# A change to a kernel

A Trainium2 kernel in raw Bass. Each change is traced through the code before it is run; then its result is given, and at the end why.

## The inputs

The reference program's inputs, by name, type and shape:

~~~text
x: float32 [1250, 512]
src: int32 [40000]
dst: int32 [40000]
edge_weight: float32 [40000]
L0_gnn_W_self: float32 [512, 512]
L0_gnn_W_neigh: float32 [512, 512]
L0_gnn_bias: float32 [512]
L0_gnn_gamma: float32 [512]
L0_gnn_beta: float32 [512]
L0_mix_Wq: float32 [512, 512]
L0_mix_bq: float32 [512]
L0_mix_Wk: float32 [512, 512]
L0_mix_bk: float32 [512]
L0_mix_Wv: float32 [512, 512]
L0_mix_bv: float32 [512]
L0_mix_Wo: float32 [512, 512]
L0_mix_bo: float32 [512]
L0_mix_W1: float32 [512, 256]
L0_mix_b1: float32 [256]
L0_mix_W2: float32 [256, 512]
L0_mix_b2: float32 [512]
L0_mix_g1: float32 [512]
L0_mix_be1: float32 [512]
L0_mix_g2: float32 [512]
L0_mix_be2: float32 [512]
L0_ffn_Wg: float32 [512, 16]
L0_ffn_bg: float32 [16]
L0_ffn_We: float32 [16, 512, 512]
L0_ffn_be: float32 [16, 512]
L1_gnn_W_conv: float32 [512, 128]
L1_gnn_b_conv: float32 [128]
L1_gnn_W_lin: float32 [128, 512]
L1_gnn_b_lin: float32 [512]
L1_mix_Wq: float32 [512, 512]
L1_mix_bq: float32 [512]
L1_mix_Wk: float32 [512, 512]
L1_mix_bk: float32 [512]
L1_mix_Wv: float32 [512, 512]
L1_mix_bv: float32 [512]
L1_mix_Wo: float32 [512, 512]
L1_mix_bo: float32 [512]
L1_mix_temperature: float32 [1]
L1_ffn_ln_g: float32 [512]
L1_ffn_ln_b: float32 [512]
L1_ffn_w_r: float32 [8, 512]
L1_ffn_b_r: float32 [8]
L1_ffn_W1: float32 [8, 512, 2048]
L1_ffn_b1: float32 [8, 2048]
L1_ffn_W2: float32 [8, 2048, 512]
L1_ffn_b2: float32 [8, 512]
~~~

## The kernel

This version passes the check below. Parts that the changes do not touch are left out, as marked.

~~~python
import math
from contextlib import ExitStack, contextmanager
import concourse.bass as bass
from concourse import mybir
ALU = mybir.AluOpType
ACT = mybir.ActivationFunctionType
F32 = mybir.dt.float32
F32R = mybir.dt.float32r
I32 = mybir.dt.int32
U32 = mybir.dt.uint32
BF16 = mybir.dt.bfloat16
AX_X = mybir.AxisListType.X
P = 128
D = 512
KD = D // P
NODES = 1250
NT = 125
T = NODES // NT
# ... lines 19 to 23 left out
BUCKET = 32
NB = -(-NODES // BUCKET)
# ... lines 26 to 31 left out
DST = NB * BUCKET
# ... lines 33 to 38 left out
EXPERTS = 8
DFF = 2048
GCN = 128
SLOT_TILES = (2 * NODES + EXPERTS * (P - 1)) // P
class Steps:
    def __init__(self, engine, semaphore):
        self.engine, self.semaphore = engine, semaphore
        self.before, self.done, self.round, self.per_round = 0, 0, None, 0
# ... lines 47 to 50 left out
    def step(self, instruction):
        instruction.then_inc(self.semaphore, 1)
        self.done += 1
    def settle(self):
        self.engine.wait_ge(self.semaphore, self.count())
    def link(self, instruction):
        self.step(instruction)
        self.settle()
    @contextmanager
    def rounds(self, n, per_round):
        self.before, self.done = self.before + self.done, 0
# ... lines 62 to 65 left out
        self.before, self.done, self.round = self.before + n * per_round, 0, None
def staggered(steps, per_round, first, second, third, n=T, ways=2):
# ... lines 68 to 98 left out
def column(a, t):
    return a[0:NT, t:t + 1] if isinstance(t, int) else a[0:NT, bass.ds(t, 1)]
# ... lines 101 to 104 left out
class Memory:
# ... lines 106 to 117 left out
    def clear(self):
        first = self.numbers[0]
        for i, number in enumerate(self.numbers):
            if i + 1 == len(self.numbers) or self.numbers[i + 1] != number + 1:
                self.nc.gpsimd.sem_clear(range(first, number + 1))
                first = self.numbers[min(i + 1, len(self.numbers) - 1)]
# ... lines 124 to 164 left out
class Positions:
# ... lines 166 to 170 left out
        self.chosen = flat[:, 2 * half:2 * half + NB * SECTION].rearrange("p (j b e) -> p j b e", j=BANKS, b=NB)
# ... lines 172 to 180 left out
        self.before, self.ones = m.sb("before_h", [P, P], BF16), m.sb("ones_h", [P, P], BF16)
# ... lines 182 to 186 left out
        self.groups, self.groups_i, self.first, self.last = (
            m.sb("groups", [NB, 1]), m.sb("groups_i", [NB, 1], I32), m.sb("first", [NB, 1]), m.sb("last", [NB, 1]))
# ... lines 189 to 207 left out
    def constants(self, nc, pool, g):
        s = self.s
        nc.gpsimd.memset(self.fill, -1.0).then_inc(s["made"], 1)
        nc.gpsimd.memset(self.ones[:], 1.0).then_inc(s["made"], 1)
        nc.gpsimd.memset(g.ones[:], 1.0).then_inc(s["made"], 1)
# ... lines 213 to 219 left out
        nc.gpsimd.memset(g.ident[:], 0.0).then_inc(s["made"], 1)
# ... lines 221 to 259 left out
    def bases(self, nc, dve, c, g):
# ... lines 261 to 274 left out
        v.tensor_tensor(self.base_h[:, 0, :], self.base, self.base_h[:, 1, :], ALU.subtract).then_inc(s["base_made"], 1)
# ... lines 276 to 305 left out
    def count(self, pe, g):
# ... lines 307 to 313 left out
        pe.matmul(self.ps_first, g.before[0:NB, 0:NB], self.groups[:], start=True, stop=True).then_inc(s["offset"], 1)
        pe.wait_ge(s["past_made"], 1)
        pe.matmul(self.ps_table, g.ones[0:NB, 0:1], self.past, start=True, stop=True).then_inc(s["tabled"], 1)
# ... lines 317 to 328 left out
        self.ones, self.ident = m.sb("ones", [P, P]), m.sb("ident", [P, P])
        self.before, self.iota = m.sb("before", [P, P]), m.sb("iota", [P, ONE_HOT])
        self.slots, self.gates = m.sb("slots", [P, 2, T], U32), m.sb("gates", [P, 2, T])
        self.from_slots, self.in_last = m.sb("from_slots", [P, 2, T], U32), m.sb("in_last", [P, T])
        self.dinv = m.sb("dinv", [P, T])
# ... lines 334 to 360 left out
def flow_attention(nc, A, g, arena):
    with ExitStack() as stack:
# ... lines 363 to 375 left out
        after = Cut(arena[:, 2 * T * DST + T * D:])
# ... lines 377 to 385 left out
        banks = m.psum("banks", [P, 8, D])
# ... lines 387 to 401 left out
        def _(sp):
# ... lines 403 to 413 left out
            sp.dma_start(g.slot_rows.rearrange("(n p) d -> p n d", p=P),
                         positions.zeros[:].unsqueeze(1).broadcast_to([P, g.slot_tiles, D])).then_inc(positions.s["zeroed"], 16)
            sp.dma_start(g.slot_out.rearrange("(n p) d -> p n d", p=P),
                         positions.zeros[:].unsqueeze(1).broadcast_to([P, SLOT_TILES + 1, D])).then_inc(positions.s["zeroed"], 16)
# ... lines 418 to 436 left out
        def _(dve):
# ... lines 438 to 480 left out
            dve.wait_ge(s["q_ready"], T)
            dve.wait_ge(s["k_ready"], T)
# ... lines 483 to 549 left out
        def _(act):
# ... lines 551 to 553 left out
            def copy_turned(done, ready, used, t, u):
                act.wait_ge(done, t + 3)
# ... lines 556 to 587 left out
            def gelu(t, u):
                act.wait_ge(s["h_done"], t + 3)
                act.wait_ge(s["f_done"], t + 1)
                nc.scalar.activation(hidden[:, u, 0, :], ps_a[:, 0:NT], ACT.Gelu, bias=b1[:, 0:1]).then_inc(s["h_ready"], 1)
                nc.scalar.activation(hidden[:, u, 1, :], ps_b[:, 0:NT], ACT.Gelu, bias=b1[:, 1:2]).then_inc(s["h_ready"], 1)
# ... lines 593 to 596 left out
        def _(pe):
            for n in ("turned_out", "v_done", "scaled_used", "w_used", "d_turned", "d_done", "f_turned", "h_done", "f_done"):
                pe.sem_inc(s[n], 2)
            pe.sem_inc(s["q_out"], 1)
            pe.sem_inc(s["k_out"], 1)
            pe.sem_inc(s["v_out"], 1)
            pe.sem_inc(s["d_out"], 1)
            pe.sem_inc(s["f_out"], 1)
            pe.sem_inc(s["h_ready"], 2)
# ... lines 606 to 608 left out
            ones = g.ones[0:NT, :]
            def turn(ready, done, source):
                def f(t, u):
# ... lines 612 to 615 left out
                    last.then_inc(done, 1)
# ... lines 617 to 626 left out
            def add_sums(t, u):
                pe.wait_ge(s["q_ready"], t + 1)
                pe.matmul(ps_q, ones, tile(q, t), start=is_tile(t, 0), stop=is_tile(t, T - 1))
                pe.wait_ge(s["k_ready"], t + 1)
# ... lines 631 to 656 left out
            def add_scaled(t, u):
# ... lines 658 to 661 left out
                if is_tile(t, T - 1):
                    pe.wait_ge(s["scaled_used"], T + 2)
                    pe.sem_inc(s["sums2_done"], 1)
# ... lines 665 to 668 left out
            def products(t, u):
# ... lines 670 to 676 left out
                if is_tile(t, T - 1):
                    pe.wait_ge(s["w_used"], T + 2)
                    pe.sem_inc(s["kv_done"], 1)
# ... lines 680 to 693 left out
            def ff_up(t, u):
                pe.wait_ge(s["f_ready"], t + 1)
                pe.wait_ge(s["h_ready"], t * 2 + 2)
# ... lines 697 to 701 left out
            def ff_down(t, u):
                pe.wait_ge(s["h_ready"], t * 2 + 4)
# ... lines 704 to 708 left out
            pe.wait_ge(s["h_ready"], T * 2 + 2)
            for t in range(SIDE[1], T):
                side(t)
def adjacency(nc, A, g, x, arena):
    BUFS = 4
    POOL_LOW = 1
    with ExitStack() as stack:
# ... lines 716 to 723 left out
        loaded, columns_made, rows_made, scaled, low_scaled, used, added, chain, arrived = (m.sem(n) for n in (
# ... lines 725 to 731 left out
        def over_columns(t, n, f):
            s = t * CHUNKS + (CHUNKS - n)
            part = edges[:, s:s + n, f] if isinstance(s, int) else edges[:, bass.ds(s, n), f]
            return part.unsqueeze(2).broadcast_to([P, n, P])
        @block.sync
        def _(sp):
# ... lines 738 to 740 left out
            late = 2 * T * DST + T * D
# ... lines 742 to 746 left out
        def _(pool):
            pool.wait_ge(loaded, 16)
            def build_rows(t, u):
# ... lines 750 to 752 left out
                last.then_inc(rows_made, 1)
# ... lines 754 to 759 left out
        def _(dve):
# ... lines 761 to 769 left out
            def add(t, u):
                at = dve.value_load(g.group_offset[0:1, t:t + 1] if isinstance(t, int)
                                    else g.group_offset[0:1, bass.ds(t, 1)], min_val=0, max_val=DST - BUCKET)
                dve.wait_ge(used, t + (BUFS + 1))
                dve.wait_ge(added, t + BUFS)
                part = totals[:, :, :, bass.ds(at, BUCKET)]
# ... lines 776 to 778 left out
            for b in range(T):
                own = weights[0:NT, b, b * NT:(b + 1) * NT]
                last = v.tensor_tensor(own, own, g.ident[0:NT, 0:NT], ALU.add)
# ... lines 782 to 784 left out
        def _(act):
            act.wait_ge(loaded, 16)
            def scale(t, u):
                act.wait_ge(rows_made, t + 1)
# ... lines 789 to 796 left out
        def _(pe):
            pe.sem_inc(used, BUFS)
            pe.sem_inc(added, BUFS)
            def product(t, u):
                pe.wait_ge(columns_made, t + 1)
                pe.wait_ge(added, t + 1)
                pe.wait_ge(rows_made, t + 1)
# ... lines 804 to 816 left out
class Experts:
    def __init__(self, nc, A, stack, arena):
# ... lines 819 to 821 left out
        self.b1, self.turned = m.sb("b1", [P, EXPERTS * FT]), m.sb("turned", [P, KD, P])
        self.ends, self.low_end = m.sb("ends", [P, EXPERTS], I32), m.sb("low_end", [P, 1], I32)
# ... lines 824 to 827 left out
    def load(self, sp, e, u):
        up, down = (w[e] if isinstance(e, int) else w[bass.ds(e, 1)].squeeze(0) for w in (self.up, self.down))
# ... lines 830 to 834 left out
ROOT_SEED = float(0x5F3759DF)
# ... lines 836 to 843 left out
class Scalars:
    def __init__(self, m, name):
        self.stats, self.both = m.sb(name + "_stats", [P, 2, 6]), m.sb(name + "_both", [P, T, 2])
# ... lines 847 to 870 left out
    def take_twice(self, v, c, x, t):
        self.moments(v, c, x, t)
        c.step(v.tensor_scalar(self.value[0:NT, 0:1], self.both[0:NT, t, 1:2], LN_EPS, None, ALU.add))
        c.link(v.tensor_scalar(self.value[0:NT, 1:2], self.both[0:NT, t, 1:2], 1.0 + LN_EPS, LN_EPS * LN_EPS, ALU.mult, ALU.add))
        inverse_square_root(v, c, self.roots[0:NT, t, :], self.value[0:NT, :], self.half_i[0:NT, :], self.y[0:NT, :], self.off[0:NT, :])
    def lifted(self, v, t):
        return v.tensor_scalar(column(self.lift, t), self.mean(t), -1.0, self.rstd(t), ALU.mult, ALU.mult)
# ... lines 878 to 885 left out
def scatter_rows(nc, g, choices):
    for i in choices:
        n, t = divmod(i, T)
        nc.gpsimd.indirect_dma_start(
            g.slot_rows, bass.IndirectOffsetOnAxis(ap=g.slots[0:NT, n, t:t + 1], axis=0),
# ... lines 891 to 893 left out
        last = nc.scalar.activation(out[:, k, :], turned[:, k, :], ACT.Identity, bias=x.ln_b[:, k:k + 1], scale=x.ln_g[:, k:k + 1])
    return last
def nodes(nc, A, g, x, arena, weights, counts, h):
    with ExitStack() as stack:
        m = Memory(nc, stack, "no_")
        def at(first, *shape):
            size = math.prod(shape)
            part = arena[:, first:first + size]
# ... lines 902 to 904 left out
        late = 2 * T * DST + T * D
        expert, gamma = at(late, KD, D), at(late, D)
        gate_w, gate_t = at(late + 2 * D, D), at(late + 3 * D, KD, EXPERTS_0)
        early = T * DST
# ... lines 909 to 911 left out
        sums = m.sb("sums", [P, 2 * DST])
        in_sum = sums[:].rearrange("p (m n) -> p m n", m=2)
        conv = sums[:, 0:T * GCN].rearrange("p (t n) -> p t n", t=T)
        agg_t = sums[:, T * GCN:T * GCN + NODES]
# ... lines 916 to 922 stand in the diff
        be = x.turned[:].rearrange("p k n -> p (k n)")
        in_degree, degree, positive, guess, root_y, root_off = (
            m.sb(n, [P, T]) for n in ("in_degree", "degree", "positive", "guess", "root_y", "root_off"))
        half_i = m.sb("half_i", [P, T], I32)
# ... lines 927 to 933 left out
        logits, equal, place, chosen, slot, _, *pick = small
        router, router_b = m.sb("router", [P, KD, EXPERTS]), m.sb("router_b", [P, EXPERTS])
        top = [m.sb("top_a", [P, T]), m.sb("top_b", [P, T])]
        least, odds = m.sb("least", [P, T]), m.sb("odds", [P, T])
        first_low, chosen_slot, gate_of = guess, (root_y, root_off), (degree, in_degree)
        in_tiles, ends, first_slot = (m.sb(n, [P, EXPERTS]) for n in ("in_tiles", "ends", "first_slot"))
        spare, last_tile = sums[:, 1200:1200 + 2 * T].rearrange("p (n t) -> p n t", n=2), total
        in_tiles_i, tile_expert = m.sb("in_tiles_i", [P, EXPERTS], I32), m.sb("tile_expert", [P, SLOT_TILES])
        n1 = Scalars(m, "n1")
        whole, shift = m.sb("whole", [P, T]), m.sb("shift", [P, T])
        banks = m.psum("banks", [P, 8, D])
# ... lines 945 to 952 stand in the diff
        block = stack.enter_context(nc.Block())
        def turn_bank(key):
            return banks[:, 4 + TURN[key] % 2, :]
        def y_bank(t):
            return banks[0:NT, (0, 7)[t % 2], :]
        @block.sync
        def _(sp):
# ... lines 960 to 968 left out
            load_matrix(sp, w_conv, A["L1_gnn_W_conv"], s["qkv_in"])
            for buffer, name in ((bq, "mix_bq"), (bk, "mix_bk"), (bv, "mix_bv"), (b_lin, "gnn_b_lin"), (bo, "mix_bo")):
                load_row(sp, buffer, A["L1_" + name], s["qkv_in"])
# ... lines 972 to 978 stand in the diff
                sp.dma_start(buffer[:], A["L1_ffn_" + name].rearrange("(k p) -> p k", p=P),
                             allow_slow_non_contiguous=True).then_inc(s["rest_in"], 16)
            sp.wait_ge(s["agg_done"], len(spans))
            x.load(sp, 0, 0)
            sp.wait_ge(s["rows_made"], T)
            sp.wait_ge(s["out_done"], T)
# ... lines 985 to 987 left out
        def _(pool):
            total = in_sum[r, 0, MID:]
# ... lines 990 to 994 left out
            total = in_sum[r, 1, :]
# ... lines 996 to 1006 left out
            pool.wait_ge(s["slots_ready"], 1)
            scatter_rows(nc, g, range(EARLY))
        @block.scalar
        def _(act):
            def evacuate(key, to, bank):
                n = TURN[key]
                act.wait_ge(s["turned_out"], n + 1)
                nc.scalar.copy(to, bank).then_inc(s["moved_out"], 1)
            evacuate(("gate_w", 0), gate_t, turn_bank(("gate_w", 0))[:, 0:KD * EXPERTS_0].rearrange("p (k e) -> p k e", k=KD))
            def ec_normal(t):
# ... lines 1017 to 1019 left out
                nc.scalar.activation(normed[r, t % 2, :], tile(g.x, t), ACT.Identity, bias=column(n1.lift, t),
# ... lines 1021 to 1029 left out
            act.wait_ge(s["dinv_spread"], 1)
            for i, span in enumerate(spans):
                nc.scalar.copy(agg_t[:, span], banks[:, 1 + i, 0:span.stop - span.start]).then_inc(s["dinv_moved"], 1)
# ... lines 1033 to 1041 left out
            act.wait_ge(s["comp_in"], 1)
            nc.scalar.activation(alloc[r], alloc[r], ACT.Sigmoid).then_inc(s["comp_ready"], 1)
            nc.scalar.activation(comp[r], comp[r], ACT.Exp).then_inc(s["comp_ready"], 1)
            def value_out(t):
                if t >= 2:
                    act.wait_ge(s["out_done"], t - 1)
                evacuate(("value", t), turned[:, t % 2, :], turn_bank(("value", t))[:, 0:KD * NT])
            def row_out(t):
                if t >= 2:
                    act.wait_ge(s["logits_done"], t - 1)
# ... lines 1052 to 1054 left out
            def lift(t):
                act.wait_ge(s["h_ready"], t + 1)
                nc.scalar.activation(tile(g.xn, t), tile(g.x, t), ACT.Identity, bias=column(shift, t),
                                     scale=n1.second(t)).then_inc(s["rows_made"], 1)
                nc.scalar.activation(tile(g.x, t), tile(g.x, t), ACT.Identity, bias=column(n1.lift, t),
                                     scale=column(whole, t)).then_inc(s["lifted"], 1)
# ... lines 1061 to 1068 left out
            act.wait_ge(s["odds_in"], 1)
            nc.scalar.activation(odds[r, :], odds[r, :], ACT.Exp).then_inc(s["odds2_ready"], 1)
            act.wait_ge(s["first_turned"], 1)
            turned_in(nc, x.turned, banks[:, 3, :].rearrange("p (k n) -> p k n", k=KD), x)
        @block.vector
        def _(dve):
            v = nc.vector
            c = Steps(dve, s["chain"])
            v.reduce_sum(in_sum[r, 0, 0:MID], counts[r, :, 0:MID].rearrange("p b n -> p n b"), AX_X).then_inc(s["summed"], 1)
            def degrees_in(i):
                part = in_degree[r, i * HALF_T:(i + 1) * HALF_T]
                dve.wait_ge(s["degrees"], i + 1)
                c.link(v.tensor_scalar(part, banks[r, (6, 3)[i], i * HALF_T:(i + 1) * HALF_T], 1.0, None, ALU.max))
# ... lines 1082 to 1084 left out
            def combine(t):
                dve.wait_ge(s["product_done"], t + 1)
                v.scalar_tensor_tensor(tile(g.x, t), banks[r, t % 3, :], column(in_degree, t), tile(g.x, t),
                                       ALU.mult, ALU.add).then_inc(s["taken"], 1)
                dve.wait_ge(s["taken"], t + 1)
                n1.take(v, c, tile(g.x, t), t)
                c.link(v.scalar_tensor_tensor(tile(g.x, t), tile(g.x, t), n1.mean(t), gamma[r], ALU.subtract, ALU.mult))
                c.link(v.scalar_tensor_tensor(tile(g.x, t), tile(g.x, t), n1.rstd(t), tile(h, t), ALU.mult, ALU.add))
                n1.take(v, c, tile(g.x, t), t)
# ... lines 1094 to 1101 stand in the diff
                c.link(v.tensor_tensor(g.dinv[r, :], guess[r, :], positive[r, :], ALU.mult))
            for t in range(T):
# ... lines 1104 to 1111 stand in the diff
            c.link(v.scalar_tensor_tensor(logit[:], logit[:], 1.0 / NODES, gate_b[:], ALU.mult, ALU.add))
            v.tensor_scalar(spread, g.ones[er, :], logit[:, 0:1], None, ALU.mult).then_inc(s["logits"], 1)
            dve.wait_ge(s["scored"], 1)
            scores = banks[:, 6, 0:EXPERTS_0]
# ... lines 1116 to 1121 stand in the diff
            c.link(v.tensor_scalar(top0[:], top0[:], total[:, 0:1], None, ALU.mult))
            dve.wait_ge(s["tail_in"], 16 * 5)
            c.link(v.reciprocal(temperature[:], temperature[:]))
            dve.wait_ge(s["qkv_in"], 16 * 10)
            v.tensor_scalar(conv_spread, g.ones[:], b_conv[:, 0:1], None, ALU.mult).then_inc(s["spread_ready"], 1)
            c.link(v.tensor_tensor(b_lin, b_lin, bo, ALU.add))
# ... lines 1128 to 1134 stand in the diff
                dve.wait_ge(s["y_taken"], t + 1)
                c.link(v.scalar_tensor_tensor(tile(g.x, t), both[r, :], top0[r, 0:1], tile(g.x, t), ALU.mult, ALU.add))
                n1.take(v, c, tile(g.x, t), t)
                if t >= 2:
                    dve.wait_ge(s["turned_out"], TURN["ln", t - 2] + 1)
                    dve.wait_ge(s["pooled"], 2 * t - 3)
                v.tensor_scalar(normed[r, t % 2, :], tile(g.x, t), n1.mean(t), n1.rstd(t), ALU.subtract,
                                ALU.mult).then_inc(s["ln_ready"], 1)
            def add_biases(t):
                for name, bank, bias, to in (("q", 1, bq, qw[r, t % 2, :]), ("k", 2, bk, kw[r, t % 2, :]),
                                             ("v", 3, bv, tile(g.xn, t))):
                    dve.wait_ge(s[name + "_done"], t + 1)
                    v.tensor_tensor(to, banks[r, bank, :], bias[r], ALU.add).then_inc(s[name + "_out"], 1)
                dve.wait_ge(s["conv_done"], t + 1)
                v.tensor_scalar(conv[r, t, :], banks[r, 6, 0:GCN], column(g.dinv, t), None, ALU.mult).then_inc(s["conv_out"], 1)
            def dots(t):
                u = t % 2
                dve.wait_ge(s["q_ready"], t + 1)
                c.step(v.reduce_sum(tile(q_sum, t), heads(qw[r, u, :]), AX_X))
                dve.wait_ge(s["k_ready"], t + 1)
                c.step(v.reduce_sum(tile(k_sum, t), heads(kw[r, u, :]), AX_X))
# ... lines 1156 to 1164 left out
            dve.wait_ge(s["dinv_moved"], len(spans))
            def aggregated(i):
                dve.wait_ge(s["agg_done"], i + 1)
                span = spans[i]
                v.tensor_tensor(agg_t[:, span], agg_t[:, span], banks[:, 1 + i, 0:span.stop - span.start],
                                ALU.mult).then_inc(s["agg_out"], 1)
# ... lines 1171 to 1182 left out
            v.tensor_tensor(comp[r], comp[r], comp[r], ALU.subtract).then_inc(s["comp_in"], 1)
            dve.wait_ge(s["comp_ready"], 2)
            c.link(v.reciprocal(tmp[r], comp[r]))
            c.link(v.tensor_tensor(comp[r], comp[r], tmp[r], ALU.mult))
            c.link(v.scalar_tensor_tensor(scale[r], comp[r], float(D), qk[r], ALU.mult, ALU.mult))
            c.link(v.tensor_tensor(scale[r], scale[r], sink[r], ALU.mult))
            c.link(v.tensor_tensor(scale[r], scale[r], alloc[r], ALU.mult))
            def value(t):
                if t >= 2:
                    dve.wait_ge(s["turned_out"], TURN["value", t - 2] + 1)
                v.tensor_tensor(heads(scaled[r, t % 2, :]), heads(tile(g.xn, t)), over_head(tile(scale, t)),
                                ALU.mult).then_inc(s["value_ready"], 1)
            def out(t):
                dve.wait_ge(s["out_done"], t + 1)
                dve.wait_ge(s["pooled"], 2 * t + 2)
                v.tensor_tensor(tile(g.x, t), tile(g.x, t), y_bank(t), ALU.add).then_inc(s["out_taken"], 1)
                dve.wait_ge(s["out_taken"], t + 1)
                n1.take_twice(v, c, tile(g.x, t), t)
                c.step(n1.lifted(v, t))
                c.step(v.tensor_scalar(column(whole, t), n1.rstd(t), 1.0, None, ALU.add))
                c.link(v.tensor_scalar(column(shift, t), n1.mean(t), -1.0, n1.second(t), ALU.mult, ALU.mult))
                dve.sem_inc(s["h_ready"], 1)
# ... lines 1205 to 1207 left out
            for i in range(len(spans)):
                aggregated(i)
            for t in range(T):
# ... lines 1211 to 1217 stand in the diff
                                   router_b[r, :].unsqueeze(1).broadcast_to(all_), ALU.add))
            numbers = g.iota[r, 0:EXPERTS].unsqueeze(1).broadcast_to(all_)
            for n in range(2):
                c.link(v.tensor_reduce(top[n][r, :], logits[r], AX_X, ALU.max))
                c.link(v.tensor_tensor(equal[r], logits[r], top[n][r, :].unsqueeze(2).broadcast_to(all_), ALU.is_equal))
                c.link(v.scalar_tensor_tensor(place[r], equal[r], -float(EXPERTS), numbers, ALU.mult, ALU.add))
                c.link(v.tensor_reduce(least[r, :], place[r], AX_X, ALU.min))
                c.link(v.tensor_tensor(pick[n][r], place[r], least[r, :].unsqueeze(2).broadcast_to(all_), ALU.is_equal))
                if n == 0:
# ... lines 1227 to 1237 stand in the diff
            c.link(v.tensor_tensor_scan(ends[:], g.ones[:, 0:EXPERTS], in_tiles[:], 0.0, ALU.mult, ALU.add))
# ... lines 1239 to 1246 stand in the diff
            for n, which in enumerate((ALU.min, ALU.max)):
                v.tensor_tensor(g.slots[r, n, :], chosen_slot[0][r, :], chosen_slot[1][r, :], which).then_inc(s["slots_ready"], 1)
            c.link(v.tensor_tensor(least[r, :], chosen_slot[0][r, :], chosen_slot[1][r, :], ALU.min))
            for t in range(T):
                v.tensor_scalar(marks[r, t, :], g.iota[r, 0:P], column(least, t), None, ALU.is_equal).then_inc(s["marked"], 1)
            c.link(v.tensor_tensor(first_low[r, :], chosen_slot[0][r, :], chosen_slot[1][r, :], ALU.is_lt))
            tiles = [P, SLOT_TILES, EXPERTS]
            c.link(v.tensor_tensor(past, ends[:].unsqueeze(1).broadcast_to(tiles),
                                   g.iota[:, 0:SLOT_TILES].unsqueeze(2).broadcast_to(tiles), ALU.is_le))
            c.link(v.reduce_sum(tile_expert[:], past, AX_X))
            c.link(v.tensor_scalar(tile_expert[:], tile_expert[:], float(EXPERTS - 1), None, ALU.min))
            c.link(v.tensor_copy(x.expert_of[:], tile_expert[:]))
            c.link(v.tensor_scalar(x.buffer_of[:], x.expert_of[:], 1, None, ALU.bitwise_and))
            for n, which in enumerate((ALU.min, ALU.max)):
                c.step(v.tensor_tensor(spare[r, n, :], chosen_slot[0][r, :], chosen_slot[1][r, :], which))
            c.settle()
            c.step(v.tensor_scalar(g.from_slots[r], spare[r], float(P), None, ALU.add))
            c.link(v.tensor_scalar(last_tile[:], ends[:, EXPERTS - 1:EXPERTS], -1.0, None, ALU.add))
            c.step(v.tensor_tensor(x.low_end[:], last_tile[:], ends[:, EXPERTS - 2:EXPERTS - 1], ALU.min))
            c.link(v.tensor_scalar(last_tile[:], last_tile[:], float(P), None, ALU.mult))
            c.link(v.tensor_scalar(g.in_last[r], spare[r, 1, :], last_tile[r, 0:1], None, ALU.subtract))
            dve.wait_ge(s["odds2_ready"], 1)
# ... lines 1269 to 1272 left out
            for n in range(2):
                c.step(v.tensor_tensor(chosen_slot[0][r, :], first_low[r, :], own[n], ALU.mult))
                c.link(v.scalar_tensor_tensor(chosen_slot[1][r, :], first_low[r, :], -1.0, own[1 - n], ALU.add, ALU.mult))
                c.link(v.tensor_tensor(g.gates[r, n, :], chosen_slot[0][r, :], chosen_slot[1][r, :], ALU.subtract))
        @block.tensor
        def _(pe):
# ... lines 1279 to 1283 left out
            def arrived(key):
                pe.wait_ge(s["moved_out"], TURN[key] + 1)
            def turn_tile(key, rows):
                bank = ring(key)
# ... lines 1288 to 1296 stand in the diff
                if t >= 3:
                    pe.wait_ge(s["taken"], t - 2)
                for b in range(T):
                    last = pe.matmul(banks[r, t % 3, :], counts[r, b, t * NT:(t + 1) * NT], g.xn[r, b, :],
# ... lines 1301 to 1305 left out
            def gate(t):
                arrived(("gate", t))
                for k in range(KD):
                    last = pe.matmul(banks[0:EXPERTS_0, 7, 0:NT], gate_t[:, k, :], h[:, t, k * NT:(k + 1) * NT],
# ... lines 1310 to 1312 left out
            for t in range(T):
                product(t)
                if t == 1:
                    pe.wait_ge(s["summed"], 1)
                    degrees(0, 6, range(HALF_T), s["degrees"])
                if t == 2:
                    pe.wait_ge(s["half_summed"], T - 1)
                    degrees(0, 3, range(HALF_T, T), s["degrees"])
                    bank = ring(("gate_w", 0))
                    for k in range(KD):
# ... lines 1323 to 1331 stand in the diff
                    gate(t - A_LAG - 1)
            for t in range(T - A_LAG, T):
                gate_turn(t)
                gate(t - 1)
            gate(T - 1)
# ... lines 1337 to 1355 stand in the diff
                pe.wait_ge(s["ln_ready"], t + 1)
                if t == 0:
                    pe.wait_ge(s["dinv_moved"], len(spans))
                turn_tile(("ln", t), normed[r, t % 2, :])
                arrived(("ln", t))
                for name, bank, matrix in (("q", 1, wq), ("k", 2, wk), ("v", 3, wv), ("conv", 6, w_conv)):
                    if t:
                        pe.wait_ge(s[name + "_out"], t)
                    elif name == "conv":
                        pe.wait_ge(s["row_ready"], 1)
                    for k in range(KD):
# ... lines 1367 to 1373 stand in the diff
                project(t)
                if t + 2 < T:
                    through_expert(t + 2)
            pe.wait_ge(s["q_out"], T)
# ... lines 1378 to 1380 left out
            for i, span in enumerate(spans):
                for b in range(T):
                    last = pe.matmul(banks[:, 1 + i, 0:span.stop - span.start], conv[r, b, :], weights[r, b, span],
                                     start=(b == 0), stop=(b == T - 1))
                last.then_inc(s["agg_done"], 1)
            def value_turn(t):
                pe.wait_ge(s["value_ready"], t + 1)
                turn_tile(("value", t), scaled[r, t % 2, :])
            def output(t):
                arrived(("value", t))
                pe.wait_ge(s["agg_out"], t // KD + 1)
                if t >= 2:
                    pe.wait_ge(s["out_taken"], t - 1)
                for k in range(KD):
                    pe.matmul(y_bank(t), turned[:, t % 2, k * NT:(k + 1) * NT], wo[:, k, :], start=(k == 0), stop=False)
                pe.matmul(y_bank(t), agg_t[:, t * NT:(t + 1) * NT], w_lin, start=False, stop=True).then_inc(s["out_done"], 1)
            def score(t):
                arrived(("row", t))
                for k in range(KD):
                    last = pe.matmul(banks[r, 6, t * EXPERTS:(t + 1) * EXPERTS], turned_row[:, t % 2, k * NT:(k + 1) * NT],
                                     router[:, k, :], start=(k == 0), stop=(k == KD - 1))
                last.then_inc(s["logits_done"], 1)
# ... lines 1403 to 1408 left out
            for t in range(T):
# ... lines 1410 to 1413 left out
                pe.wait_ge(s["rows_made"], t + 1)
                turn_tile(("row", t), tile(g.xn, t))
                if t:
                    score(t - 1)
# ... lines 1418 to 1426 stand in the diff
                        pe.wait_ge(s["marked"], t + 1)
                    last = pe.matmul(banks[:, 3, k * P:(k + 1) * P], g.xn[r, t, k * P:(k + 1) * P], marks[r, t, :],
                                     start=(t == 0), stop=(t == T - 1))
            last.then_inc(s["first_turned"], 1)
def expert_tiles(nc, A, g, x):
    with ExitStack() as stack:
# ... lines 1433 to 1435 left out
        b2, marks = m.sb("b2", [P, EXPERTS, D]), m.sb("marks", [P, T, P])
# ... lines 1437 to 1439 left out
        names = ("weights_ready rows_loaded rows_turned rows_ready up_done hidden_ready tiles_done y_out y_stored finished low_done low_scaled low_added b2_in"
                 " all_done high_scaled high_added marked marks_turned marks_ready last_done summed out_stored")
# ... lines 1442 to 1447 left out
        def entry(engine, table, t, most):
            return engine.value_load(table[0:1, bass.ds(t, 1)], min_val=0, max_val=most)
        def last_end(engine):
            return engine.value_load(x.ends[0:1, EXPERTS - 1:EXPERTS], min_val=0, max_val=SLOT_TILES)
# ... lines 1452 to 1458 left out
        def _(sp):
# ... lines 1460 to 1462 left out
            with sp.Fori(0, EXPERTS // 2 - 1) as j:
                for u in range(2):
                    last_tile = sp.value_load(x.ends[0:1, bass.ds(j * 2 + u, 1)], min_val=0, max_val=SLOT_TILES)
# ... lines 1466 to 1472 left out
        def _(pool):
            def announce(e):
                for part in ("up", "down"):
                    pool.wait_ge(x.loaded[e % 2, part], 16 * (e // 2 + 1))
                    pool.sem_inc(s["weights_ready"], 1)
            announce(0)
            scatter_rows(nc, g, range(EARLY, 2 * T))
            for e in range(1, EXPERTS):
                announce(e)
            pool.wait_ge(s["weights_ready"], 2 * EXPERTS)
# ... lines 1483 to 1485 left out
            pool.sem_inc(s["low_done"], 1)
            pool.wait_ge(s["low_done"], 1)
            for t in range(T):
                nc.gpsimd.indirect_dma_start(
                    g.xn[0:NT, t, :], None, g.slot_out,
                    bass.IndirectOffsetOnAxis(ap=g.from_slots[0:NT, 0, t:t + 1], axis=0)).then_inc(g.low_gathered[t], 16)
# ... lines 1492 to 1499 left out
            pool.sem_inc(s["all_done"], 1)
            pool.wait_ge(s["all_done"], 1)
            for t in range(T):
                nc.gpsimd.indirect_dma_start(
                    g.xn[0:NT, t, :], None, g.slot_out,
                    bass.IndirectOffsetOnAxis(ap=g.from_slots[0:NT, 1, t:t + 1], axis=0)).then_inc(g.gathered[t], 16)
# ... lines 1506 to 1513 left out
        def _(dve):
# ... lines 1515 to 1521 left out
            for t in range(T):
                nc.vector.tensor_scalar(marks[0:NT, t, :], g.iota[0:NT, 0:P], g.in_last[0:NT, t:t + 1], g.gates[0:NT, 1, t:t + 1],
                                        ALU.is_equal, ALU.mult).then_inc(s["marked"], 1)
            dve.wait_ge(s["b2_in"], 16)
            with used_tiles(dve) as t:
                e = entry(dve, x.expert_of, t, EXPERTS - 1)
# ... lines 1528 to 1530 left out
                nc.vector.tensor_tensor(y[:], ps_y[:], b2[:, bass.ds(e, 1), :].squeeze(1), ALU.add).then_inc(s["y_out"], 1)
# ... lines 1532 to 1537 left out
        def _(act):
            def load_rows(t):
                act.dma_start(rows_in[:], in_rows[bass.ds(t, 1)].squeeze(0)).then_inc(s["rows_loaded"], 16)
            with used_tiles(act) as t:
                e = entry(act, x.expert_of, t, EXPERTS - 1)
                act.wait_ge(s["y_out"], t + 1)
                act.dma_start(out_rows[bass.ds(t, 1)].squeeze(0), y[:]).then_inc(s["y_stored"], 16)
                act.wait_ge(s["tiles_done"], t + 1)
                for f in range(FC):
                    act.wait_ge(s["up_done"], t * FC + (f + 1))
                    for i in range(KD):
                        last = nc.scalar.activation(hidden_t[:, f * KD + i, :], ps_h[:, f % 2, i, :],
                                                    ACT.Gelu, bias=x.b1[:, bass.ds(e * FT + (f * KD + i), 1)])
# ... lines 1551 to 1555 left out
            for n, first in enumerate(range(0, T, KD)):
                act.wait_ge(s["marks_turned"], n + 1)
                size = min(KD, T - first) * NT
                nc.scalar.copy(turned_marks[:, first * NT:first * NT + size], mark_bank(n)[:, 0:size]).then_inc(s["marks_ready"], 1)
            act.wait_ge(s["y_stored"], last_end(act) * 16)
            act.sem_inc(s["finished"], 1)
            act.wait_ge(s["rows_loaded"], last_end(act) * 16 + 16)
            act.sem_inc(s["finished"], 1)
            act.wait_ge(s["finished"], 2)
        @block.tensor
        def _(pe):
            pe.sem_inc(s["hidden_ready"], 2)
            pe.sem_inc(s["tiles_done"], 1)
            def turn_rows(t):
                pe.wait_ge(s["rows_loaded"], t * 16 + 16)
                for k in range(KD):
                    last = pe.transpose(ps_t[:, k * P:(k + 1) * P], rows_in[:, k * P:(k + 1) * P], g.ident[:])
                last.then_inc(s["rows_turned"], 1)
            for n, amount in (("rows_loaded", 16), ("rows_turned", 1), ("rows_ready", 1)):
                pe.sem_inc(s[n], amount)
            with used_tiles(pe) as t:
                e = entry(pe, x.expert_of, t, EXPERTS - 1)
# ... lines 1578 to 1592 left out
                for f in range(FC):
# ... lines 1594 to 1596 left out
                    for i in range(f * KD, (f + 1) * KD):
                        last = pe.matmul(ps_y[:], hidden_t[:, i, :],
                                         x.weights[:, bass.ds(buffer * (2 * HALF) + (HALF + i * D), D)],
                                         start=(i == 0), stop=(i == FT - 1))
                last.then_inc(s["tiles_done"], 1)
            pe.wait_ge(s["marked"], T)
            pe.wait_ge(s["rows_ready"], last_end(pe) + 1)
            for n, first in enumerate(range(0, T, KD)):
                for i in range(min(KD, T - first)):
                    last = pe.transpose(mark_bank(n)[:, i * NT:(i + 1) * NT], marks[0:NT, first + i, :], g.ident[0:NT, 0:NT])
# ... lines 1607 to 1634 left out
    arrays, A = {}, {}
# ... lines 1636 to 1641 left out
        A[name] = nc.dram_tensor(name, a.shape, _mybir.dt.from_np(a.dtype), kind="ExternalInput").ap()
# ... lines 1643 to 1646 left out
~~~

## The check

Each version is built for the chip and then run in the instruction-level simulator with its race detector on. The run must end, and the outputs must be finite and agree with the reference within bounds. A version can fail by a data race, a semaphore race, a deadlock, NaN or inf, wrong values, a read of memory that it has not written, or a refusal by the build. The simulator fills memory that was never written with NaN and refuses most reads of bytes that still belong to an earlier tile.

## Change 1, to the kernel above

~~~diff
--- before.py
+++ after.py
@@ -916,7 +916,9 @@
         spans = [slice(i * KD * NT, min((i + 1) * KD * NT, NODES)) for i in range(-(-T // KD))]
         past = sums[:, 800:800 + SLOT_TILES * EXPERTS].rearrange("p (s e) -> p s e", e=EXPERTS)
         marks = sums[:, 2 * DST - T * P:].rearrange("p (t n) -> p t n", t=T)
-        before_tile = sums[:, 1100:1100 + (T + 1) * EXPERTS].rearrange("p (t e) -> p t e", e=EXPERTS)
+        up_to = sums[:, 1016:1016 + EXPERTS * T].rearrange("p (e t) -> p e t", e=EXPERTS)
+        same_expert = sums[:, 1096:1096 + EXPERTS * T].rearrange("p (e t) -> p e t", e=EXPERTS)
+        before_less_all = sums[:, 2 * DST - T * P:2 * DST - T * P + NT]
         normed, turned = m.sb("normed", [P, 2, D]), m.sb("turned", [P, 2, KD * NT])
         qw, kw, both = m.sb("qw", [P, 2, D]), m.sb("kw", [P, 2, D]), m.sb("both", [P, D])
         scaled, turned_row, b1_rows, conv_spread = kw, qw, both[:, 0:P], both[:, P:2 * P]
@@ -945,8 +947,8 @@
         names = ("own_in qkv_in rest_in tail_in half_summed weight_summed summed degrees weight_degrees product_done taken "
                  "ec_ready ec_normed turned_out moved_out gate_done logits scored shifted_ready chosen fetched odds_ready gate_ready "
                  "spread_ready row_done row_ready y_done y_taken ln_ready pooled q_done k_done v_done conv_done q_out k_out v_out conv_out "
-                 "q_ready k_ready dotted comp_in comp_ready dinv_spread dinv_moved agg_done agg_out value_ready out_done out_taken h_ready lifted rows_made "
-                 "logits_done picked counted odds_in odds2_ready slots_ready marked first_turned "
+                 "q_ready k_ready dotted comp_in comp_ready expert_in0 expert_in1 expert_in2 expert_in3 roots_ready dinv_spread dinv_moved agg_done agg_out value_ready out_done out_taken h_ready lifted rows_made "
+                 "logits_done order_ready picked counted odds_in odds2_ready slots_ready marked first_turned "
                  "chain")
         s = {n: m.sem(n) for n in names.split()}
         r = slice(0, NT)
@@ -972,7 +974,8 @@
             sp.dma_start(w_lin, A["L1_gnn_W_lin"]).then_inc(s["qkv_in"], 16)
             sp.wait_ge(s["chosen"], 1)
             e = sp.value_load(best[0:1, 0:1], min_val=0, max_val=EXPERTS_0 - 1)
-            sp.dma_start(expert, A["L0_ffn_We"][bass.ds(e, 1)].squeeze(0).rearrange("(k p) n -> p k n", p=P)).then_inc(s["fetched"], 16)
+            for k in range(KD):
+                sp.dma_start(expert[:, k, :], A["L0_ffn_We"][bass.ds(e, 1)].squeeze(0)[k * P:(k + 1) * P, :]).then_inc(s[f"expert_in{k}"], 16)
             sp.dma_start(be, A["L0_ffn_be"][bass.ds(e, 1)].squeeze(0).partition_broadcast(P)).then_inc(s["fetched"], 16)
             load_matrix(sp, wo, A["L1_mix_Wo"], s["rest_in"])
             for buffer, name in ((x.ln_g, "ln_g"), (x.ln_b, "ln_b")):
@@ -1094,8 +1097,8 @@
                 n1.lifted(v, t).then_inc(s["ec_ready"], 1)
             def inverse_root():
                 dve.wait_ge(s["weight_degrees"], 1)
-                c.link(v.tensor_scalar(positive[r, :], banks[r, 6, 0:T], 0.0, None, ALU.is_gt))
-                c.link(v.tensor_tensor(degree[r, :], banks[r, 6, 0:T], positive[r, :], ALU.mult))
+                c.link(v.tensor_scalar(positive[r, :], banks[r, 3, T:2 * T], 0.0, None, ALU.is_gt))
+                c.link(v.tensor_tensor(degree[r, :], banks[r, 3, T:2 * T], positive[r, :], ALU.mult))
                 c.link(v.tensor_tensor(degree[r, :], degree[r, :], positive[r, :], ALU.subtract))
                 c.link(v.tensor_scalar(degree[r, :], degree[r, :], 1.0, None, ALU.add))
                 inverse_square_root(v, c, guess[r, :], degree[r, :], half_i[r, :], root_y[r, :], root_off[r, :])
@@ -1104,8 +1107,6 @@
                 if t == HALF_T:
                     degrees_in(1)
                 combine(t)
-                if t == 7:
-                    inverse_root()
             er = slice(0, EXPERTS_0)
             dve.wait_ge(s["gate_done"], 1)
             c.link(v.reduce_sum(logit[:], banks[er, 7, 0:NT], AX_X))
@@ -1116,6 +1117,8 @@
             c.link(v.max(top0[:], scores))
             v.max_index(best[:], top0[:], scores).then_inc(s["chosen"], 1)
             v.tensor_scalar(shifted[:], scores, top0[:, 0:1], None, ALU.subtract).then_inc(s["shifted_ready"], 1)
+            inverse_root()
+            dve.sem_inc(s["roots_ready"], 1)
             dve.wait_ge(s["odds_ready"], 1)
             c.link(v.reciprocal(total[:], total[:]))
             c.link(v.max(top0[:], odds0[:]))
@@ -1128,7 +1131,7 @@
             dve.wait_ge(s["row_done"], 1)
             v.tensor_tensor(b_lin, b_lin, banks[:, 6, :], ALU.add).then_inc(s["row_ready"], 1)
             dve.wait_ge(s["row_ready"], 1)
-            dve.wait_ge(s["fetched"], 32)
+            dve.wait_ge(s["fetched"], 16)
             def after_expert(t):
                 dve.wait_ge(s["y_done"], t + 1)
                 v.tensor_tensor(both[r, :], y_bank(t), be[r, :], ALU.add).then_inc(s["y_taken"], 1)
@@ -1211,7 +1214,11 @@
                 out(t)
                 if t + 3 < T:
                     value(t + 3)
-            c.step(v.memset(before_tile[:, 0, :], 0.0))
+            c.step(v.memset(same_expert[:], 1.0))
+            dve.wait_ge(s["out_done"], T)
+            v.tensor_tensor(before_less_all[r], g.before[r, r], g.ones[r, r], ALU.subtract).then_inc(s["order_ready"], 1)
+            c.settle()
+            c.step(v.memset(same_expert[:, :, 0:1], 0.0))
             dve.wait_ge(s["logits_done"], T)
             all_ = [NT, T, EXPERTS]
             c.link(v.tensor_tensor(logits[r], banks[r, 6, 0:T * EXPERTS].rearrange("p (t e) -> p t e", t=T),
@@ -1227,11 +1234,11 @@
                     c.link(v.scalar_tensor_tensor(logits[r], pick[n][r], -3e38, logits[r], ALU.mult, ALU.add))
             v.tensor_tensor(chosen[r], pick[0][r], pick[1][r], ALU.add).then_inc(s["picked"], 1)
             v.tensor_tensor(odds[r, :], top[1][r, :], top[0][r, :], ALU.subtract).then_inc(s["odds_in"], 1)
-            dve.wait_ge(s["counted"], 2)
-            ps_counts = banks[:, 2, 0:2 * T * EXPERTS].rearrange("p (m t e) -> p m t e", m=2, t=T)
-            for t in range(T):
-                c.link(v.tensor_tensor(before_tile[:, t + 1, :], before_tile[:, t, :], ps_counts[:, 1, t, :], ALU.add))
-            c.link(v.tensor_scalar(in_tiles[:], before_tile[:, T, :], float(P - 1), None, ALU.add))
+            dve.wait_ge(s["counted"], 1)
+            before_counts = banks[:, 1, 0:T * EXPERTS].rearrange("p (t e) -> p t e", t=T)
+            c.link(v.tensor_tensor_scan(up_to.rearrange("p e t -> p (e t)"), same_expert.rearrange("p e t -> p (e t)"),
+                                        banks[:, 2, T * EXPERTS:2 * T * EXPERTS], 0.0, ALU.mult, ALU.add))
+            c.link(v.tensor_scalar(in_tiles[:], up_to[:, :, T - 1], float(P - 1), None, ALU.add))
             c.link(v.tensor_copy(in_tiles_i[:], in_tiles[:]))
             c.link(v.tensor_scalar(in_tiles_i[:], in_tiles_i[:], 7, None, ALU.logical_shift_right))
             c.link(v.tensor_copy(in_tiles[:], in_tiles_i[:]))
@@ -1239,8 +1246,9 @@
             c.step(v.tensor_copy(x.ends[:], ends[:]))
             c.link(v.tensor_tensor(first_slot[:], ends[:], in_tiles[:], ALU.subtract))
             c.link(v.tensor_scalar(first_slot[:], first_slot[:], float(P), None, ALU.mult))
-            c.link(v.tensor_tensor(slot[r], before_tile[r, 0:T, :], first_slot[r, :].unsqueeze(1).broadcast_to(all_), ALU.add))
-            c.link(v.tensor_tensor(slot[r], slot[r], ps_counts[r, 0], ALU.add))
+            c.link(v.tensor_tensor(slot[r], up_to[r].rearrange("p e t -> p t e"), first_slot[r, :].unsqueeze(1).broadcast_to(all_), ALU.add))
+            dve.wait_ge(s["counted"], 2)
+            c.link(v.tensor_tensor(slot[r], slot[r], before_counts[r], ALU.add))
             for n in range(2):
                 c.link(v.tensor_tensor(place[r], slot[r], pick[n][r], ALU.mult))
                 c.link(v.reduce_sum(chosen_slot[n][r, :], place[r], AX_X))
@@ -1288,9 +1296,9 @@
                 for k in range(KD):
                     last = pe.transpose(bank[:, k * NT:(k + 1) * NT], rows[:, k * P:(k + 1) * P], g.ident[r, r])
                 last.then_inc(s["turned_out"], 1)
-            def degrees(n, bank, tiles, done):
+            def degrees(n, bank, tiles, done, first=0):
                 for t in tiles:
-                    last = pe.matmul(banks[r, bank, t:t + 1], in_sum[r, n, t * NT:(t + 1) * NT], g.ones[r, 0:1],
+                    last = pe.matmul(banks[r, bank, first + t:first + t + 1], in_sum[r, n, t * NT:(t + 1) * NT], g.ones[r, 0:1],
                                      start=True, stop=True)
                 last.then_inc(done, 1)
             def product(t):
@@ -1323,9 +1331,9 @@
                         last = pe.transpose(bank[:, k * EXPERTS_0:(k + 1) * EXPERTS_0], gate_w[0:EXPERTS_0, k * P:(k + 1) * P],
                                             g.ident[0:EXPERTS_0, 0:EXPERTS_0])
                     last.then_inc(s["turned_out"], 1)
-                if t == 6:
+                if t == 8:
                     pe.wait_ge(s["weight_summed"], T - 1)
-                    degrees(1, 6, range(T), s["weight_degrees"])
+                    degrees(1, 3, range(T), s["weight_degrees"], T)
                 if t >= A_LAG:
                     gate_turn(t - A_LAG)
                 if t > A_LAG:
@@ -1337,19 +1345,22 @@
             pe.wait_ge(s["logits"], 1)
             pe.matmul(banks[:, 6, 0:EXPERTS_0], spread, g.ident[0:EXPERTS_0, 0:EXPERTS_0], start=True,
                       stop=True).then_inc(s["scored"], 1)
-            for t in range(T):
-                last = pe.matmul(banks[:, 1 + t // KD, t % KD * NT:(t % KD + 1) * NT], column(g.dinv, t).broadcast_to([NT, P]),
-                                 g.ident[r, r], start=True, stop=True)
-            last.then_inc(s["dinv_spread"], 1)
             pe.wait_ge(s["tail_in"], 16 * 5)
             pe.transpose(ring(("b1", 0))[:, 0:P], b1_rows, g.ident[:]).then_inc(s["turned_out"], 1)
             pe.wait_ge(s["qkv_in"], 16 * 10)
             pe.wait_ge(s["spread_ready"], 1)
             pe.matmul(banks[:, 6, :], conv_spread, w_lin, start=True, stop=True).then_inc(s["row_done"], 1)
+            pe.wait_ge(s["roots_ready"], 1)
+            for t in range(T):
+                last = pe.matmul(banks[:, 1 + t // KD, t % KD * NT:(t % KD + 1) * NT], column(g.dinv, t).broadcast_to([NT, P]),
+                                 g.ident[r, r], start=True, stop=True)
+            last.then_inc(s["dinv_spread"], 1)
             def through_expert(t):
                 if t >= 2:
                     pe.wait_ge(s["y_taken"], t - 1)
                 for k in range(KD):
+                    if t == 0:
+                        pe.wait_ge(s[f"expert_in{k}"], 16)
                     last = pe.matmul(y_bank(t), h[:, t, k * NT:(k + 1) * NT], expert[:, k, :], start=(k == 0), stop=(k == KD - 1))
                 last.then_inc(s["y_done"], 1)
             def project(t):
@@ -1367,7 +1378,6 @@
                         last = pe.matmul(banks[r, bank, 0:GCN] if name == "conv" else banks[r, bank, :],
                                          turned[:, t % 2, k * NT:(k + 1) * NT], matrix[:, k, :], start=(k == 0), stop=(k == KD - 1))
                     last.then_inc(s[name + "_done"], 1)
-            pe.wait_ge(s["fetched"], 32)
             through_expert(0)
             through_expert(1)
             for t in range(T):
@@ -1418,9 +1428,11 @@
             score(T - 1)
             pe.wait_ge(s["picked"], 1)
             picked = chosen[r].rearrange("p t e -> p (t e)")
+            by_expert = chosen[r].rearrange("p t e -> p e t")
             half_n = T * EXPERTS
-            pe.matmul(banks[r, 2, 0:half_n], g.before[r, r], picked, start=True, stop=True).then_inc(s["counted"], 1)
-            pe.matmul(banks[:, 2, half_n:2 * half_n], g.ones[r, :], picked, start=True, stop=True).then_inc(s["counted"], 1)
+            pe.wait_ge(s["order_ready"], 1)
+            pe.matmul(banks[:, 2, half_n:2 * half_n], g.ones[r, :], by_expert, start=True, stop=True).then_inc(s["counted"], 1)
+            pe.matmul(banks[r, 1, 0:half_n], before_less_all[r], picked, start=True, stop=True).then_inc(s["counted"], 1)
             for k in range(KD):
                 for t in range(T):
                     if k == 0:
~~~

### Trace

1. Diff, in order.
   - `before_tile` gives way to `up_to`, `same_expert` and `before_less_all`, all in `sums`.
   - Six semaphores are added: `expert_in0..3`, `roots_ready`, `order_ready`.
   - The expert load becomes four DMAs. `fetched` now counts only `be`.
   - `inverse_root` reads bank 3, columns T to 2T, and moves from combine 7 to after `shifted_ready`, followed by `sem_inc(roots_ready)`.
   - DVE's wait on `fetched` drops to 16.
   - DVE builds `same_expert` and `before_less_all`. A segmented scan replaces ten adds. `slot` uses `up_to` and bank 1.
   - `degrees` gains `first`. The weight degrees move from t=6, bank 6 to t=8, bank 3.
   - The dinv spread moves behind `row_done` and waits on `roots_ready`.
   - PE waits per expert slice, and its wait on `fetched` goes.
   - The counting matmuls are swapped. One reads `by_expert`, the other writes bank 1.

2. Layout of `sums`. NB = ceil(1250/32) = 40, DST = 1280, so the width is 2560. SLOT_TILES = (2500+1016)//128 = 27, so `past` is 800:1016. `up_to` is 1016:1096, `same_expert` 1096:1176, `spare` 1200:1220. `marks` starts at 1280 and `before_less_all` is 1280:1405. The new names are disjoint from `past` and `spare`. They overlap `conv` (0:1280), `agg_t` (1280:2530) and `marks`. The home of `small` is left out.

3. Does the first memset hit `conv` while PE still reads it? `aggregated(i)` waits `agg_done >= i+1` for all three spans, and `conv` is last read by those matmuls. Closed before the memset.

4. Does `before_less_all` overwrite live `agg_t`? The last reader is `output(9)`, whose final matmul makes `out_done` 10. The line `dve.wait_ge(s["out_done"], T)` stands just before the write. The writes by ACT and DVE to `agg_t` precede that through `dinv_moved` and `agg_out`. Afterwards `marks[:, 0]` overwrites it on DVE, but DVE has by then passed `counted >= 2`, the completion of the matmul that reads it. Both sides close.

5. Are the new operands written in time? `same_expert` is set to 1.0 on all partitions, then `c.settle()`, then zero at t=0 of each expert as a chain step. Later links settle that step before the scan. PE waits `picked` and `order_ready` before its matmuls. `order_ready` is attached to the subtraction itself, so it signals completion.

6. Scan arithmetic. With flat order (e t), state = same*state + count. At index 0 the factor is 0 times 0.0; at index 10 it is 0, so the sum restarts; at 79 it holds expert 7's total. `by_expert` supplies counts in the order e, t, matching columns 80:160. `up_to[:, :, 9]` is therefore the total per expert that `before_tile[:, T, :]` was.

7. Slot arithmetic. `up_to` includes tile t, where the removed array excluded it. The matmul with `before - ones` gives (chosen earlier in the tile) minus (chosen in the whole tile). The sum is exclusive tile total plus earlier rows, as before. `ones[r, r]` covers all 125 rows, so the cancellation is complete. All are small integers, so the result is unchanged.

8. Legality. The scan has one PSUM input and one SBUF input, within the limit the Trainium skill's PSUM page gives for VectorE. `by_expert` is [125, 8, 10] strided against an output of 80 columns: a dim-0 partition step and two free steps, 80 elements on each side. The Trainium skill does not say that a builder requires equal rank; no printed line shows a refusal.

9. Banks at counting. PE writes bank 2, then bank 1. MATMULs complete in program order (the Trainium skill, TensorE page), so `counted >= 1` means the bank 2 result. DVE scans bank 2 while PE may write bank 1: different banks. The prior reader of bank 1 was `aggregated(0)`, covered by PE's `agg_out` waits. DVE reads bank 1 only after `counted >= 2`.

10. Weight degrees in bank 3. At t=2 PE writes columns 5:10; DVE reads them in `degrees_in(1)` at t=5 through a link. At t=8 PE writes columns 10:20. Could these collide? `product(8)` waits `taken >= 6`, which combine 5 gives, and that follows the linked read. Column `first + t` runs 10 to 19, matching `T:2 * T`. Products use banks 0 to 2, so nothing else printed uses bank 3 there.

11. `inverse_root` against later PE work. Before `roots_ready`, PE writes bank 6, the b1 ring bank and bank 6 again. Bank 3 is next written by the dinv spread, after `roots_ready`. That increment is a sequencer one, but the preceding `c.link` of `g.dinv` has waited for completion, so neither the bank nor `g.dinv` races. The weight sums in 1280:2530 are overwritten by ACT only after `dinv_spread`, hence after the weight matmuls.

12. Can the new PE order deadlock? PE now needs `spread_ready` before `dinv_spread`. DVE reaches `spread_ready` after `odds_ready`, so ACT must signal `odds_ready` before `act.wait_ge(s["dinv_spread"], 1)`. ACT's lines around that wait are left out; no cycle can be shown from printed lines. DVE itself waits `weight_degrees`, issued at t=8, then proceeds. `row_done` comes ahead of PE's wait on `roots_ready`, and `roots_ready` comes before `spread_ready` on DVE, so those two engines form no loop. PE's b1 transpose before the spread only brings turned output earlier.

13. Expert slices. Each has its own semaphore reaching 16 for one DMA, the full count the Trainium skill's DMA page demands. PE waits slice k before the first matmul using it; later t inherit this. `[k*P:(k+1)*P, :]` carries rows k*128+p, the same as the former rearrangement. `be` is read only by DVE, which waits 16. A hidden reader of `fetched` is not assumed.

14. y banks. `through_expert(0)` and `(1)` write banks 0 and 7. ACT may still be copying banks 1 to 3, which `project(0)` guards by waiting `dinv_moved >= 3`. Bank 0's last product was taken before the gate logits chain.

15. Weighing. No printed line yields a fault. The riskiest new access is `before_less_all` over `agg_t`, closed by the `out_done` wait. What remains is the unseen ACT order around `odds_ready`, where a hang would arise, and the builder's acceptance of the three-dimensional moving operand. The forecast is a pass.

Verdict before the run: it passes the check (chance of passing: 82 in 100).

### Result

The version passed the check. It also gave the right result on a Trainium2 chip.

## Why change 1 passed

A near version failed with a data race:

~~~text
PsumBankConflict: PSUM bank conflict (core 0): DVE READ(no_banks) and the earlier PE WRITE(no_banks) both use PSUM bank 2, partitions 0-31, and nothing orders them: the earlier instruction is PE instruction #3065 and engine DVE is only synchronized with PE instructions through #3064.
Prior Instruction I-10585 :  PE Matmult out=[dt.float32@no_banks_set+1024:[[4096, 125], [1, 80]]] in=[dt.float32@no_small3_set:[[80, 125], [1, 80]], dt.float32@no_sums_set+1280:[[2560, 125], [1, 125]]] start_tensor_calc=True stop_tensor_calc=True tile_size=(128, 128) tile_position=(0, 0)  update:S[no_counted]++1
[cut]
~~~

From that version to this one:

~~~diff
--- before.py
+++ after.py
@@ -1236,5 +1236,5 @@
             v.tensor_tensor(odds[r, :], top[1][r, :], top[0][r, :], ALU.subtract).then_inc(s["odds_in"], 1)
             dve.wait_ge(s["counted"], 1)
-            before_counts = banks[:, 2, 0:T * EXPERTS].rearrange("p (t e) -> p t e", t=T)
+            before_counts = banks[:, 1, 0:T * EXPERTS].rearrange("p (t e) -> p t e", t=T)
             c.link(v.tensor_tensor_scan(up_to.rearrange("p e t -> p (e t)"), same_expert.rearrange("p e t -> p (e t)"),
                                         banks[:, 2, T * EXPERTS:2 * T * EXPERTS], 0.0, ALU.mult, ALU.add))
@@ -1433,5 +1433,5 @@
             pe.wait_ge(s["order_ready"], 1)
             pe.matmul(banks[:, 2, half_n:2 * half_n], g.ones[r, :], by_expert, start=True, stop=True).then_inc(s["counted"], 1)
-            pe.matmul(banks[r, 2, 0:half_n], before_less_all[r], picked, start=True, stop=True).then_inc(s["counted"], 1)
+            pe.matmul(banks[r, 1, 0:half_n], before_less_all[r], picked, start=True, stop=True).then_inc(s["counted"], 1)
             for k in range(KD):
                 for t in range(T):
~~~

The easiest place to break is the early start of the scan. DVE passes `dve.wait_ge(s["counted"], 1)` when only the first counting matmul is known to be complete, and scans `banks[:, 2, T * EXPERTS:2 * T * EXPERTS]`. The second matmul may still be writing.

In this version that matmul writes `banks[r, 1, 0:half_n]`, another bank. DVE reads it through `before_counts` only after `dve.wait_ge(s["counted"], 2)`. The first matmul and the scan share bank 2, and the wait for 1 orders them.

The near version kept both results in bank 2. The message names that pair: a PE write at element offset 1024 (byte 4096, the start of bank 2), 80 columns, from `no_sums_set+1280`, which is `before_less_all`. It is PE #3065, while DVE is synchronized only through #3064. Columns 0:80 and 80:160 do not overlap, but that does not help. The deciding rule is per bank and 32-partition quadrant, not per address; it comes from the message and the Trainium skill's PSUM page, which agree. That page measured such overlaps on trn2 as `PSUM_COLLISION` with damaged data. The near version on a chip: not run.

The other reuse, `before_less_all` over `agg_t`, is held by `dve.wait_ge(s["out_done"], T)`.

The trace in hindsight. The forecast was right. Step 9 decided it: after `counted >= 1` the scan reads bank 2 while PE may write bank 1, and bank 1 is read only after `counted >= 2`. Step 15 ranked the `agg_t` reuse as riskiest, though the near run broke at step 9's place.



Step 10 places the read at t=5 and the columns at 5:10, which rests on `HALF_T`, whose definition is left out. Step 7 takes the contents of `g.before` from unprinted lines. Step 12 left ACT's order around `odds_ready` open, and step 8 the acceptance of `by_expert`; the pass settles both.

To carry over. When a wait is lowered so that an engine starts on the first of two PE results, check that the second result lies in another PSUM bank (or quadrant) than the one being read; disjoint columns of one bank are not enough.
